# A change to a kernel

A Trainium2 kernel in raw Bass. Each change is traced through the code before it is run; then its result is given, and at the end why.

## The inputs

From the reference program:

~~~python
kernel_name = 'mk_macaron_d1_jaxref_r4_9a4957'
~~~

The reference program's inputs, by name, type and shape:

~~~text
L0_attn_x: float32 [4, 1024, 256]
L0_attn_ln_w: float32 [256]
L0_attn_ln_b: float32 [256]
L0_attn_W_in: float32 [256, 1120]
L0_attn_conv_w: float32 [4, 1, 544]
L0_attn_conv_b: float32 [544]
L0_attn_A_log: float32 [64]
L0_attn_Dp: float32 [64]
L0_attn_dt_bias: float32 [64]
L0_attn_rms_w: float32 [512]
L0_attn_W_out: float32 [512, 256]
L0_ffn_router_w: float32 [8, 256]
L0_ffn_w1: float32 [8, 256, 512]
L0_ffn_w2: float32 [8, 512, 256]
~~~

## The kernel

This version passes the check below. Parts that the changes do not touch are left out, as marked.

~~~python
import math
from contextlib import ExitStack
import concourse.bass as bass
from concourse import mybir
F32, F16, U8 = mybir.dt.float32, mybir.dt.float16, mybir.dt.uint8
U32, I32 = mybir.dt.uint32, mybir.dt.int32
ALU = mybir.AluOpType
ACT = mybir.ActivationFunctionType
AX = mybir.AxisListType
ds = bass.ds
P = 128
B, T, D = 4, 1024, 256
E, HID = 8, 512
QT = P // B
NT = B * T // P
KD, KH = D // P, HID // P
HT = NT // 2
UNIT = 64
CAP = UNIT * P
NS = 48
WSCALE = 64.0
WN = E * KD * HID
# ... lines 23 to 25 left out
DI, DS_, DC, NH = 512, 16, 4, 64
HP = DI // NH
NB = DI // P
C_ID, C_HALF, C_QM, C_IOTA, C_ECAP, C_TAB, C_OCT, C_TOK, C_PAD, C_UNIT = range(10)
GT_, NG = 4, 8
HG = NG // 2
PACK = 8
PHASES = (((4, 24), (6, 8), (8, 39)), ((3, 16), (5, 16), (6, 8), (8, 31)))
OLD = (4, 5)
TILES = (2 * NT * P + E * (P - 1)) // P
LT = -(-TILES // PACK) * PACK
# ... lines 37 to 49 left out
def settled(r):
    i = [groups for groups, _ in PHASES[r]].index(OLD[r]) + 1
    left = 2 * OLD[r] * GT_ + E - 1 - first_tile(r, i)
    for _, n in PHASES[r][i:-1]:
# ... lines 54 to 66 stand in the diff
A_LOG_MAX = 88.0
LOG1P = ((0.4144192636013031, -0.962152361869812, 0.0742628201842308),
         (0.45970457792282104, -0.6549577116966248, 0.5710303783416748),
# ... lines 70 to 73 left out
V_LNW, V_LNB, V_CW, V_CB, V_RMS, V_DTB, V_DP, V_AL = range(8)
# ... lines 75 to 78 left out
def slot_of(r, s):
    return r * LT + s
# ... lines 81 to 86 left out
def takes(r, s):
    return sum(1 for m in TILE_AT if m % NTAKE == 0 and m <= slot_of(r, s))
# ... lines 89 to 92 left out
    def link(self, ins):
        self.n += 1
        ins.then_inc(self.sem, 1)
        self.eng.wait_ge(self.sem, self.n)
def build(nc, a, out):
    with ExitStack() as ctx:
        def sb(name, shape, dt=F32):
            return ctx.enter_context(nc.sbuf_tensor(name, shape, dt))
        def sem(name):
            return ctx.enter_context(nc.semaphore(name))
        banks = [ctx.enter_context(nc.psum_tensor(f"bank{i}", [P, 512], F32)) for i in range(6)]
# ... lines 104 to 106 left out
        weights = sb("weights", [P, 4 * 2 * WN], U8)
        halves = [weights[:, i * 2 * WN:(i + 1) * 2 * WN].bitcast(F16) for i in range(4)]
        w1, w2 = dict(zip("hl", halves[0:2])), dict(zip("hl", halves[2:4]))
        X = sb("X", [P, NT * D])
# ... lines 111 to 113 left out
        def const(i, n=None):
            return cst[:, C_OFF[i]:C_OFF[i] + (n or C_W[i])]
        ident = const(C_ID)
        ident16, before16, ones16, upto16, past16, chunk16 = (cst16[:, i * P:(i + 1) * P] for i in range(6))
        mv = sb("mv", [P, 2 * NT])
# ... lines 119 to 125 stand in the diff
        lake = sb("lake", [P, LAKE])
        used = [0]
        def carve(cols, dt=F32, rows=P, of=arena):
            n = cols * (1 if dt != F16 else 0) or cols // 2
            at, used[0] = used[0], used[0] + n
            assert used[0] <= (ARENA if of is arena else LAKE), used[0]
            v = of[0:rows, at:at + n]
            return v if dt == F32 else v.bitcast(dt)
# ... lines 134 to 137 left out
        drow32 = [carve(GT_ * ROW // 2, of=lake) for p in range(2)]
        xT = [carve(2 * 2 * D, F16, of=lake) for p in range(2)]
        drow32 += [carve(GT_ * ROW // 2, of=lake) for p in range(2)]
        drow = [t.bitcast(F16) for t in drow32]
# ... lines 142 to 145 left out
        ixf = sb("ixf", [P, 2 * GT_])
# ... lines 147 to 149 left out
        ed = [sb(f"ed{p}", [P, GT_]) for p in range(2)]
        den = sb("den", [P, GT_])
        rk = sb("rk", [P, GT_ * E])
        prod = sb("prod", [P, 2 * GT_ * E])
        counted = [sb(f"counted{p}", [P, E]) for p in range(2)]
# ... lines 155 to 163 stand in the diff
        ntf = sb("ntf", [P, 2 * E])
        avail = sb("avail", [P, 2 * E])
# ... lines 166 to 173 left out
        tabe = sb("tabe", [P, LT])
        tabi = sb("tabi", [1, LT // 2], I32)
        octf = sb("octf", [1, NS + NS // PACK])
# ... lines 177 to 184 stand in the diff
        hl = [carve(HID, F16) for p in range(HB)]
        ysb = [carve(D) for p in range(YB)]
        experts_end = used[0]
# ... lines 188 to 195 stand in the diff
        bd = carve(NH * B * HP)
        GT = carve(DI)
        xo = [carve(D), sb("xo", [P, D])]
        used[0] = experts_end
        diagD = carve(DI)
        upto = carve(QT * P, F16)
# ... lines 202 to 245 left out
        def S(name):
            if name not in s:
                s[name] = sem(name)
            return s[name]
        def hold(eng, name):
            eng.sem_inc(S(f"held_{name}"), 1)
        def until(routing, label):
            for at in routing:
                if at == label:
# ... lines 255 to 262 stand in the diff
        ov = out.rearrange("b (k t) d -> k b t d", t=QT)
        NCHUNK = E
# ... lines 265 to 287 left out
        def weight_part(k):
            n, j = k // 2, k % 2
            w, at = (w1, w2)[n // NCHUNK], (n % NCHUNK) * 1024 + j * 512
            return n, w["h"][:, at:at + 512], w["l"][:, at:at + 512], stage[n % NSTAGE][:, j * 512:(j + 1) * 512]
        def split_high(act, k):
            n, hi, lo, raw = weight_part(k)
            act.wait_ge(S(f"stage_in{n % NSTAGE}"), 16 * (n // NSTAGE + 1))
            act.activation(hi, raw, ACT.Copy, scale=WSCALE).then_inc(S("high_done"), 1)
# ... lines 296 to 302 left out
        def route_dve(dve, r, chain):
            g0 = r * NG
            if r == 0:
# ... lines 306 to 308 left out
                dve.scalar_tensor_tensor(out=by_half[:, :, 1], in0=rw[:, :].rearrange("p (c e) -> p c e", e=E), scalar=WSCALE,
                                         in1=by_half[:, :, 0], op0=ALU.mult, op1=ALU.subtract).then_inc(S("rw_low"), 1)
            def start_count():
                dve.tensor_copy(counted[0][:, :], const(C_ECAP)).then_inc(S("counted"), 1)
            def stats(g):
# ... lines 314 to 324 left out
                dve.tensor_scalar(row(var, g, GT_), v, EPS, None, ALU.add).then_inc(S("var"), 1)
            def norm(g):
                dve.wait_ge(S("rstd"), g0 + g + 1)
# ... lines 328 to 334 left out
            def low(g):
                d = drow[g % HG].rearrange("p (j c) -> p j c", c=ROW)
                for h in range(2):
                    q = 2 * g0 + pair(g, h)
                    dve.wait_ge(S("hi"), q + 1)
                    dve.tensor_tensor(d[:, 2 * h:2 * h + 2, D:2 * D], xh[q % 4].rearrange("p (j c) -> p j c", c=D),
                                      d[:, 2 * h:2 * h + 2, 0:D], ALU.subtract).then_inc(S("lo"), 1)
            oh4 = oh[:, :].rearrange("p (j two e) -> p j two e", two=2, e=E)
            rk4 = rk[:, :].rearrange("p (j e) -> p j e", e=E)
            pr4 = prod[:, :].rearrange("p (j two e) -> p j two e", two=2, e=E)
            def choose(g):
                dve.wait_ge(S("logit_ps"), 2 * g0 + pair(g, 1) + 1)
# ... lines 347 to 352 left out
                dve.tensor_tensor(dm[g % 2][:, :], top[:, :, 1], top[:, :, 0], ALU.subtract).then_inc(S("dm"), 1)
# ... lines 354 to 357 left out
                chain.link(dve.tensor_tensor(oh[:, :].rearrange("p (c e) -> p c e", e=E),
                                          const(C_IOTA).unsqueeze(1).to_broadcast([P, 2 * GT_, E]),
                                          ixf[:, :].unsqueeze(2).to_broadcast([P, 2 * GT_, E]), ALU.is_equal))
                chain.link(dve.tensor_tensor(ohb[g % 2][:, :].rearrange("p (j e) -> p j e", e=E), oh4[:, :, 0], oh4[:, :, 1],
                                          ALU.add))
# ... lines 363 to 368 stand in the diff
                                          counted[p][:, :].unsqueeze(1).to_broadcast([P, GT_, E]), ALU.add))
# ... lines 370 to 390 stand in the diff
                two = groups > OLD[r]
                cols, j = -(-n // PACK) * PACK, 2 * E if two else E
                dve.wait_ge(S("counted"), r * (NG + 1) + groups + 1)
                chain.link(dve.tensor_tensor(cnt[:, 0:E], counted[groups % 2][:, :], const(C_ECAP), ALU.subtract))
                if last:
                    dve.tensor_copy(padi[:, :], counted[0][0:1, :]).then_inc(S("pad"), 1)
# ... lines 397 to 458 left out
            if r:
                dve.wait_ge(S("m_intra"), NT)
            norm(0)
            low(0)
            for g in range(NG):
# ... lines 464 to 476 left out
                if r == 0 and g == HG:
                    for k in range(2 * NCHUNK, 2 * NCHUNK + 6):
                        split_low(dve, k)
                if g + 1 < NG:
                    low(g + 1)
# ... lines 482 to 489 stand in the diff
                        split_low(dve, k)
                if r == 0 and g == HG:
# ... lines 492 to 494 left out
                    for late in range(HG + 2, NG):
                        stats(late)
                    yield ("stats", NG - 1)
# ... lines 498 to 504 stand in the diff
            if r == 0:
                act.wait_ge(S("const_in"), 48)
                by_half = rwf[:, :].rearrange("p (c two e) -> p c two e", two=2, e=E)
                act.activation(by_half[:, :, 0], rw[:, :].rearrange("p (c e) -> p c e", e=E), ACT.Copy, scale=WSCALE)\
                    .then_inc(S("rw_high"), 1)
            def turned_rows(g):
                for h in range(2):
# ... lines 512 to 515 left out
                    act.activation(xT[h][:, :], banks[h][:, :].bitcast(F16), ACT.Copy).then_inc(S("xt"), 1)
            def rows(g):
                d = drow[g % HG].rearrange("p (j c) -> p j c", c=ROW)
                if g0 + g >= HG:
                    act.wait_ge(S(f"scat_{g % HG}"), 16 * 2 * GT_ * ((g0 + g) // HG))
# ... lines 521 to 528 left out
            def ratio(g):
                act.wait_ge(S("dm"), g0 + g + 1)
                act.activation(ed[g % 2][:, :], dm[g % 2][:, :], ACT.Exp, scale=1.0 / WSCALE).then_inc(S("ed"), 1)
# ... lines 532 to 552 left out
        def route_pe(pe, r):
            g0 = r * NG
# ... lines 555 to 557 left out
            def turned_rows(g):
                for h in range(2):
# ... lines 560 to 563 left out
                    to = banks[h][:, :].bitcast(F16)
                    for x in range(2):
                        for c in range(2 * KD):
                            at = (2 * h + x) * ROW + c * P
# ... lines 568 to 570 left out
            def logits(g):
                for h in range(2):
                    q = 2 * g0 + pair(g, h)
                    pe.wait_ge(S("xt"), q + 1)
                    if g0 + g:
                        pe.wait_ge(S("ohb"), g0 + g)
# ... lines 577 to 583 left out
            def ranks(g):
                pe.wait_ge(S("ohb"), g0 + g + 1)
                if g0 + g:
                    pe.wait_ge(S("slot"), g0 + g)
                o, to = ohb[g % 2], rank_ps
# ... lines 589 to 597 left out
            for g in range(NG):
                ranks(g)
                yield ("ranks", g)
                if g == 0 and r:
                    pe.wait_ge(S("m_GT"), NT)
                    pe.wait_ge(S("m_x"), NT)
# ... lines 604 to 608 left out
        def route_pool(pool, r):
            g0 = r * NG
# ... lines 611 to 613 left out
            def power_of(g):
                pool.wait_ge(S("var"), g0 + g + 1)
                hold(pool, "pool")
                pool.tensor_tensor(row(rstd, g, GT_), row(var, g, GT_), row(mhalf, g, GT_), ALU.pow).then_inc(S("rstd"), 1)
            def spare():
                hold(pool, "pool")
                for i in range(SPARE):
                    pool.dma_start(disp[E * CAP + i * P:E * CAP + (i + 1) * P, :], zrow[:, :]).then_inc(S("spare"), 16)
            power_of(0)
            power_of(1)
            yield ("power", 1)
            if r == 0:
                pool.memset(zrow[:, :], 0.0).then_inc(S("zrow_set"), 1)
# ... lines 627 to 633 stand in the diff
                if g + 2 < (NG if r else HG + 2):
                    power_of(g + 2)
                    yield ("power", g + 2)
                pool.wait_ge(S("slot"), g0 + g + 1)
                pool.wait_ge(S("lo"), 2 * g0 + pair(g, 1) + 1)
                pool.wait_ge(S("tok"), g0 + g + 1)
                hold(pool, "pool")
# ... lines 641 to 647 stand in the diff
                        power_of(late)
                    yield ("power", NG - 1)
        def pads(eng, r, experts):
            eng.wait_ge(S("zrow_set"), 2)
            eng.wait_ge(S("pad"), r + 1)
            for e in experts:
                at = eng.value_load(padi[0:1, e:e + 1], min_val=0, max_val=(E - 1) * CAP + NT * P)
                eng.dma_start(disp[ds(at, P), :], zrow[:, :]).then_inc(S("padded"), 16)
        def sent(eng, r, groups):
            for j in range(HG):
                uses = len(range(j, r * NG + groups, HG))
                if uses:
                    eng.wait_ge(S(f"scat_{j}"), 16 * 2 * GT_ * uses)
        def padded(eng, r):
            eng.wait_ge(S("padded"), 16 * E * (r + 1))
            eng.wait_ge(S("spare"), 16 * SPARE)
        COMBINE_AT, LOAD_AT, STORE_AT = 53, 57, 58
        EARLY = TILES - COMBINE_AT
# ... lines 666 to 673 left out
        def pool_tail(r, s):
            return s >= last_first(r) + XIN
        def rows_in(r, s):
            m = slot_of(r, s)
            return sum(16 if pool_tail(*TILE_AT[j]) else 32 for j in TILE_AT if j <= m and j % XIN == m % XIN)
        def tails_in(r, s):
# ... lines 680 to 686 stand in the diff
                i = phase_of(r, s)
                if s == first_tile(r, i):
# ... lines 689 to 691 left out
                at = first_row(sp, words, r, s)
# ... lines 693 to 698 left out
                was = before(XIN, r, s)
                if was:
# ... lines 701 to 710 stand in the diff
                    if s == LOAD_AT:
                        all_stored(sp, number(r, settled(r)))
                    n = TILES - LOAD_AT
                    for k in range((s - LOAD_AT) * EARLY // n, (s - LOAD_AT + 1) * EARLY // n):
# ... lines 715 to 721 left out
        def experts_store(pool, r, routing, turns=()):
            until(routing, ("sent", 3, 2 * GT_ - 1) if r else ("power", NG - 1))
            words = {}
            for s in range(TILES):
                n = number(r, s)
                if s + XIN < TILES and pool_tail(r, s + XIN):
                    if s == last_first(r):
                        pool.wait_ge(S("table"), phase_no(r, len(PHASES[r]) - 1) + 1)
                        padded(pool, r)
                        sent(pool, r, NG)
                    at = first_row(pool, words, r, s + XIN)
# ... lines 733 to 739 stand in the diff
                hold(pool, "pool")
                place = slot_of(r, s) % NIDX
                pool.indirect_dma_start(ychosen, bass.IndirectOffsetOnAxis(ap=didx[:, place:place + 1], axis=0),
                                        ysb[n % YB][:, :], None).then_inc(S(f"yst_{n % YB}"), 16)
# ... lines 744 to 752 left out
        def experts_pe(pe, r, routing, turns=()):
            until(routing, ("logits", 4) if r else ("turned", 5))
            words = {}
# ... lines 756 to 774 left out
            def up(s):
                n, at = number(r, s), slot_of(r, s) % XIN
                pe.wait_ge(S(f"xin_{at}"), rows_in(r, s))
# ... lines 778 to 790 left out
            def down(s):
                n = number(r, s)
                pe.wait_ge(S("hl"), n + 1)
                if n >= 2:
                    pe.wait_ge(S("ysb"), n - 1)
# ... lines 796 to 815 left out
        def down_ps(n):
            return banks[4 + n % 2][:, 0:D]
        ACT_AT = ({1: ("rows", 6), 2: ("ratio", 5), 4: ("turned", 6), 8: ("rows", 7), 9: ("ratio", 6), 11: ("turned", 7),
                   14: ("ratio", 7)},
# ... lines 820 to 826 stand in the diff
            def relu(s):
                n = number(r, s)
# ... lines 829 to 833 left out
                act.activation(hr[n % 2][:, :], up_ps(n)[:, :], ACT.Relu, scale=1.0 / WSCALE).then_inc(S("hr"), 1)
# ... lines 835 to 838 left out
            def yout(s):
                n = number(r, s)
# ... lines 841 to 847 stand in the diff
                if s >= 2:
                    yout(s - 2)
                if s in ACT_AT[r]:
                    until(routing, ACT_AT[r][s])
                if s in ACT_TURNS and r == 0:
# ... lines 853 to 866 left out
        def experts_dve(dve, r, routing, chain, turns=()):
            def take(s0):
                w = min(NTAKE, TILES - s0)
                if pool_tail(r, s0):
                    dve.wait_ge(S(f"tail_in{slot_of(r, s0) // NTAKE % 2}"), tails_in(r, s0))
                for s in range(s0, s0 + w):
                    if not pool_tail(r, s):
                        dve.wait_ge(S(f"xin_{slot_of(r, s) % XIN}"), rows_in(r, s))
                    was = before(NIDX, r, s)
                    if was:
# ... lines 877 to 888 stand in the diff
                if n >= 2:
                    dve.wait_ge(S("hl"), n - 1)
                dve.tensor_tensor(hq[n % 2][:, :], hr[n % 2][:, :], hr[n % 2][:, :], ALU.mult).then_inc(S("hq"), 1)
# ... lines 892 to 895 left out
                dve.tensor_tensor(hl[n % HB][:, :], hq[n % 2][:, :], hh[n % HB][:, :], ALU.subtract).then_inc(S("hl"), 1)
            until(routing, ("place", 3) if r else ("split",))
            for s in range(TILES):
                low(number(r, s))
                if s % NTAKE == 1:
                    take(s - 1)
                if s in DVE_AT[r]:
                    until(routing, DVE_AT[r][s])
                if s in DVE_TURNS and r == 0:
# ... lines 905 to 934 stand in the diff
            for b in range(B):
                act.dma_start(out[b].rearrange("(k t) d -> t k d", t=QT)[:, g * n:(g + 1) * n, :],
                              X[b * QT:(b + 1) * QT, g * n * D:(g + 1) * n * D].rearrange("t (k d) -> t k d", d=D))\
# ... lines 938 to 956 left out
        def after(eng, name, count):
            if count > 0:
                eng.wait_ge(S(name), count)
        def inside(k):
            return 0 <= k < NT
# ... lines 962 to 969 left out
        def mamba_dve(dve, routing, chain):
# ... lines 971 to 976 left out
            for n in range(3):
# ... lines 978 to 981 left out
                dve.tensor_tensor(rest_of_bias[:, :], rest_of_bias[:, :], part, ALU.subtract).then_inc(S("m_one"), 1)
# ... lines 983 to 991 left out
            dve.tensor_scalar(negA[:, :], negA[:, :], -1.0, None, ALU.mult).then_inc(S("m_negA"), 1)
            dve.wait_ge(S("m_negA"), 1)
            def stats(k):
                dve.wait_ge(S("m_xsum"), 32 * (k + 1))
# ... lines 996 to 999 left out
                dve.tensor_scalar(ma[:, 9:10], ma[:, 7:8], 1.0 + EPS, EPS * EPS, ALU.mult, ALU.add).then_inc(S("m_va"), 1)
            def norm(k):
                dve.wait_ge(S("m_ra"), k + 1)
                after(dve, "m_xm", k)
                dve.tensor_scalar(xn[:, :], Xk(k), ma[:, 6:7], ma[:, 11:12], ALU.subtract, ALU.mult).then_inc(S("m_xn"), 1)
                dve.tensor_scalar(ma[:, 12:13], ma[:, 10:11], 1.0, None, ALU.add).then_inc(S("m_shift"), 1)
# ... lines 1006 to 1130 left out
        def mamba_pool(pool, routing):
# ... lines 1132 to 1146 left out
            def add_out(k):
                pool.wait_ge(S("m_x"), k + 1)
                pool.wait_ge(S("m_xm"), k + 1)
                pool.dma_start(Xk(k), xo[k % 2][:, :], accum_op=ALU.add).then_inc(S("m_xout"), 16)
            def add_carried(k):
                pool.wait_ge(S("m_yd"), k + 1)
                pool.wait_ge(S("m_yi"), k + 1)
                pool.dma_start(yi[k % 2][:, :], yc[:, :], accum_op=ALU.add).then_inc(S("m_car"), 16)
            def add_state(k):
                pool.wait_ge(S("m_hn"), k + 1)
                pool.wait_ge(S("m_Hd"), k + 1)
                pool.dma_start(Hs[:, :], hn[:, :], accum_op=ALU.add).then_inc(S("m_state"), 16)
            def add_turned(k):
                p = k % 2
                pool.wait_ge(S("m_yw"), 64 * (k + 1))
# ... lines 1162 to 1170 stand in the diff
                if inside(i + 3):
                    add_choice(i + 3, 0)
                    yield ("choice", i + 3, 0)
# ... lines 1174 to 1190 left out
                if i == NT:
                    until(routing, ("sent", 0, 2 * GT_ - 1))
# ... lines 1193 to 1201 stand in the diff
                sp.wait_ge(S("m_dtx"), k + 1)
                after(sp, "m_intra", k)
# ... lines 1204 to 1206 left out
            def move(k):
# ... lines 1208 to 1211 left out
                for j in range(4):
                    sp.dma_start(whole.rearrange("(b t) (j c) -> j t b c", b=B, j=4)[j],
# ... lines 1214 to 1230 stand in the diff
            act.wait_ge(S("m_in"), 16 * 6)
            act.wait_ge(S("m_alog"), 2)
            act.activation(negA[:, :], negA[:, :], ACT.Exp).then_inc(S("m_expA"), 1)
            act.wait_ge(S("table"), len(PHASES[0]))
# ... lines 1235 to 1246 stand in the diff
                act.activation(ee[:, :], sums_ps, ACT.Exp, scale=1.0 / ASCALE).then_inc(S("m_ee"), 1)
            def decays(k, g):
# ... lines 1249 to 1256 left out
            def turned_gate(k):
                act.wait_ge(S("m_GTp"), k + 1)
                after(act, "m_o", k)
                act.activation(GT[:, :], banks[1][:, :], ACT.Copy).then_inc(S("m_GT"), 1)
            def gate_in(k):
# ... lines 1262 to 1264 left out
                act.activation(tz[:, :], banks[3][:, :], ACT.Tanh, scale=0.5).then_inc(S("m_tz"), 1)
            def shifted(k):
                act.wait_ge(S("m_shift"), 2 * (k + 1))
                act.activation(Xk(k), Xk(k), ACT.Identity, scale=ma[:, 12:13], bias=ma[:, 13:14]).then_inc(S("m_xm"), 1)
            def normed(k):
                act.wait_ge(S("m_xT"), k + 1)
                after(act, "m_z", k - 1)
                for c in range(KD):
                    m = act.activation(xnT[k % 2][:, c * P:(c + 1) * P], banks[0][:, c * P:(c + 1) * P], ACT.Identity,
                                       scale=vc(V_LNW, c, 1), bias=vc(V_LNB, c, 1))
                m.then_inc(S("m_xnT"), 1)
            def out_of_heads(k):
                after(act, "m_yw", 64 * k)
                act.wait_ge(S("m_intra"), k + 1)
                act.activation(y1[:, :].rearrange("t (b r e) -> t r b e", b=B, e=HP),
                               banks[6][:, :].rearrange("t (r b e) -> t r b e", b=B, e=HP), ACT.Copy).then_inc(S("m_y1"), 1)
            def tanh_conv(k):
# ... lines 1282 to 1285 left out
                act.activation(th[:, :], cv[k % 2][:, :], ACT.Tanh, scale=0.5).then_inc(S("m_th"), 1)
            def steps(k):
# ... lines 1288 to 1290 left out
                act.activation(v_[:, :], v_ps, ACT.Copy).then_inc(S("m_v"), 1)
                act.wait_ge(S("m_abs"), 2 * k + 1)
                act.activation(e_[:, :], vabs[:, :], ACT.Exp, scale=-1.0).then_inc(S("m_abs"), 1)
            def factors(k):
# ... lines 1295 to 1304 left out
            def channels_bc(k):
# ... lines 1306 to 1310 left out
                act.activation(taps(p, DC - 1, QT)[:, NB], banks[2][:, 0:P].rearrange("p (b t) -> p b t", t=QT),
                               ACT.Copy).then_inc(S("m_Ub"), 1)
            def channels(k):
# ... lines 1314 to 1317 left out
                for j in range(NB):
                    act.activation(cv[p][:, j * P:(j + 1) * P], banks[1][:, j * P:(j + 1) * P], ACT.Identity,
                                   scale=vc(V_CW, j * DC + DC - 1, 1), bias=vc(V_CB, j, 1))
                act.activation(taps(p, DC - 1, QT)[:, 0:NB], banks[1][:, :].rearrange("p (j b t) -> p j b t", b=B, t=QT),
                               ACT.Copy).then_inc(S("m_U"), 1)
            def high_log(k):
                act.wait_ge(S("m_log"), k + 1)
                after(act, "m_Lp", 4 * (k - 1))
                act.activation(a16[k % 2][:, 0:NH], a_[:, :], ACT.Copy).then_inc(S("m_high"), 1)
            def spread_c(k):
                act.wait_ge(S("m_g"), k + 1)
                after(act, "m_inter", k - 1)
                act.activation(cm[k % 2][:, :], bc[k % 2][B * DS_:, :], ACT.Copy).then_inc(S("m_cm"), 1)
            def finish(k):
# ... lines 1332 to 1334 left out
                act.activation(xo[k % 2][:, :], banks[5][:, 0:D], ACT.Identity, scale=mss[:, 2:3]).then_inc(S("m_x"), 1)
            def skipped(k):
                act.wait_ge(S("m_xdp"), k + 1)
                after(act, "m_G", k - 1)
                act.activation(yi[k % 2][:, :], banks[3][:, :], ACT.Copy).then_inc(S("m_yd"), 1)
            def state(k):
                act.wait_ge(S("m_sp"), k + 1)
                after(act, "m_state", 16 * k)
                act.activation(hn[:, :], banks[7][:, 0:DI // 2], ACT.Copy).then_inc(S("m_hn"), 1)
            def turned_b(k):
                act.wait_ge(S("m_cbp"), k + 1)
                act.wait_ge(S("m_cb"), k + 1)
                act.activation(bt[k % 2][:, :], bt_ps, ACT.Copy).then_inc(S("m_bt"), 1)
            for i in range(FIRST, LAST):
                if inside(i):
# ... lines 1350 to 1358 stand in the diff
                    decays(i, 3)
                if inside(i - 1):
# ... lines 1361 to 1610 left out
def constants():
# ... lines 1612 to 1614 left out
    same = p // QT == q // QT
    parts = {
        C_ID: p == q,
        C_HALF: np.where(p < B * DS_, 0.25, 0.5) * (p % (B * DS_) // DS_ == q // QT),
        C_QM: p % QT <= np.arange(QT)[None, :],
        C_IOTA: np.broadcast_to(np.arange(E)[None, :], (P, E)),
# ... lines 1621 to 1627 stand in the diff
    }
    c32 = np.concatenate([np.asarray(parts[i], np.float32) for i in range(len(C_W))], axis=1)
    c16 = np.concatenate([p == q, p < q, np.ones((P, P), bool), same & (p <= q), same & (p > q),
                          p // QT == q % (B * DS_) // DS_], axis=1).astype(np.float16)
    s_, t = np.arange(P)[None, None, :], np.arange(QT)[None, :, None]
    r_ = np.arange(P)[:, None, None]
    upto = (r_ // QT == s_ // QT) & (r_ > s_) & (r_ % QT <= t)
    return np.ascontiguousarray(c32), c16, upto.reshape(P, QT * P).astype(np.float16)
def kernel(**inputs):
# ... lines 1637 to 1640 left out
    c32, c16, upto = constants()
# ... lines 1642 to 1664 left out
~~~

## The check

Each version is built for the chip and then run in the instruction-level simulator with its race detector on. The run must end, and the outputs must be finite and agree with the reference within bounds. A version can fail by a data race, a semaphore race, a deadlock, NaN or inf, wrong values, a read of memory that it has not written, or a refusal by the build. The simulator fills memory that was never written with NaN and refuses most reads of bytes that still belong to an earlier tile. The race detector takes semaphore waits and drains, with what follows from them, as order. Queue order serves between TensorE's matmuls and transposes, except in the row-tile case below; on another engine it does not order a compute instruction's write after an earlier compute instruction's read, whatever the distance. It also counts as data races, when nothing orders them, two engines on one PSUM bank and 32-partition quadrant, reads included; two matmuls from different row tiles of one tiling mode into one bank and quadrant; and two Pool instructions in which different Q7 cores both read or both write the same 16 partitions, the cores being counted from each operand's start partition. A wait on an engine's compute instruction covers its earlier compute instructions. Most reads of SBUF or PSUM bytes last written under another tensor's name are refused, padding included.

## Change 1, to the kernel above

~~~diff
--- before.py
+++ after.py
@@ -54,13 +54,14 @@
         left -= min(max(left - E, 0), n)
     return last_first(r) + left
 XIN, YB, HB = 8, 3, 3
-ROW = 2 * D + 6
+TAIL = 5
+ROW = 2 * D + 2 * TAIL
 SPARE = TILES - 2 * NT
 NTAKE = 4
 NIDX, NYL = 20, 8
 NSTAGE = 8
 XTH_FREE = 2 * (NSTAGE + 3)
-ARENA, LAKE = 8984, 8952
+ARENA, LAKE = 9000, 8952
 CLAMP = -110.0
 DOWN = 2.0 ** -20
 ASCALE = 128.0
@@ -119,7 +120,7 @@
         var = sb("var", [P, NT])
         rstd = sb("rstd", [P, NT])
         mhalf = sb("mhalf", [P, NT])
-        disp = nc.dram_tensor("disp", (E * CAP + SPARE * P, ROW), F16, kind="Internal").ap()
+        disp = nc.dram_tensor("disp", (E * CAP + SPARE * P, ROW // 2), F32, kind="Internal").ap()
         turned_y = nc.dram_tensor("turned_y", (2 * P, DI), F32, kind="Internal").ap()
         ychosen = nc.dram_tensor("ychosen", (2 * NT * P + 2 * P * LT, D), F32, kind="Internal").ap()
         arena = sb("arena", [P, ARENA])
@@ -155,9 +156,9 @@
         slotf = sb("slotf", [P, 2 * GT_])
         sloti = [sb(f"sloti{p}", [P, 2 * GT_], U32) for p in range(4)]
         didx = sb("didx", [P, NIDX], U32)
-        place = [sb(f"place{p}", [P, 3 * NTAKE]) for p in range(2)]
-        wts = sb("wts", [P, 2 * NT])
-        zrow = sb("zrow", [P, ROW], F16)
+        place = [sb(f"place{p}", [P, 4 * NTAKE]) for p in range(2)]
+        share = sb("share", [P, NIDX])
+        zrow = sb("zrow", [P, ROW // 2])
         cnt = sb("cnt", [P, 2 * E])
         padi = sb("padi", [1, E], I32)
         nti = sb("nti", [P, 2 * E], I32)
@@ -177,8 +178,8 @@
         octi = sb("octi", [1, LT // PACK], I32)
         used[0] = 0
         xTh = [carve(4 * P, F16) for p in range(XIN)]
-        tails = carve(XIN * 3)
-        xtail = [tails[:, p * 3:(p + 1) * 3].bitcast(F16) for p in range(XIN)]
+        tails = carve(XIN * TAIL)
+        xtail = [tails[:, p * TAIL:(p + 1) * TAIL] for p in range(XIN)]
         hr = [carve(HID) for p in range(2)]
         hq = [carve(HID) for p in range(2)]
         hh = [carve(HID, F16) for p in range(HB)]
@@ -188,8 +189,8 @@
         used[0] = 0
         stage = [carve(1024) for p in range(NSTAGE)]
         used[0] = 0
-        yl = [carve(2 * D, of=lake) for p in range(NYL)]
-        yg = [sb(f"yg{p}", [P, 2 * D]) for p in range(2)]
+        yls = carve(NYL * 2 * D, of=lake)
+        yl = [yls[:, p * 2 * D:(p + 1) * 2 * D] for p in range(NYL)]
         st = sb("st", [P, 6 * GT_])
         used[0] = 0
         R = carve(NH * QT)
@@ -255,8 +256,6 @@
                     return
         def Xk(k):
             return X[:, ds(k * D, D)] if not isinstance(k, int) else X[:, k * D:(k + 1) * D]
-        def tail(t):
-            return t[:, 2 * D:ROW].bitcast(F32)
         def row(t, k, n):
             return t[:, ds(k * n, n)]
         xv = a["x"].rearrange("b (k t) d -> k b t d", t=QT)
@@ -363,6 +362,9 @@
                 dve.sem_inc(S("ohb"), 1)
             def place_rows(g):
                 p, ranks = g % 2, rank_ps
+                words = drow32[g % HG].rearrange("p (j c) -> p j c", c=ROW // 2)
+                dve.wait_ge(S("ed"), g0 + g + 1)
+                dve.tensor_scalar(den[:, :], ed[p][:, :], 1.0, 2.0 * WSCALE, ALU.add, ALU.mult)
                 dve.wait_ge(S("rank_ps"), g0 + g + 1)
                 dve.wait_ge(S("counted"), r * (NG + 1) + g + 1)
                 chain.link(dve.tensor_tensor(rk4, ranks[:, 0:GT_ * E].rearrange("p (j e) -> p j e", e=E),
@@ -370,21 +372,14 @@
                 dve.tensor_tensor(counted[1 - p][:, :], counted[p][:, :], ranks[:, GT_ * E:(GT_ + 1) * E], ALU.add)\
                     .then_inc(S("counted"), 1)
                 for x in range(2):
-                    m = dve.tensor_tensor(pr4[:, :, x], oh4[:, :, x], rk4, ALU.mult)
-                chain.link(m)
-                chain.link(dve.tensor_reduce(slotf[:, :], prod[:, :].rearrange("p (c e) -> p c e", e=E), AX.X, ALU.add))
+                    dve.tensor_tensor(pr4[:, :, x], oh4[:, :, x], rk4, ALU.mult)
                 if g0 + g >= HG:
                     dve.wait_ge(S(f"scat_{g % HG}"), 16 * 2 * GT_ * ((g0 + g) // HG))
-                first = drow32[g % HG].rearrange("p (j c) -> p j c", c=ROW // 2)[:, :, D + 2]
-                chain.link(dve.tensor_copy(first, ixf[:, :].rearrange("p (j two) -> p j two", two=2)[:, :, 0]))
+                chain.link(dve.reciprocal(words[:, :, D + 3], den[:, :]))
+                dve.tensor_tensor(words[:, :, D + 4], words[:, :, D + 3], ed[p][:, :], ALU.mult)
+                dve.tensor_copy(words[:, :, D + 2], ixf[:, :].rearrange("p (j two) -> p j two", two=2)[:, :, 0])
+                chain.link(dve.tensor_reduce(slotf[:, :], prod[:, :].rearrange("p (c e) -> p c e", e=E), AX.X, ALU.add))
                 dve.tensor_copy(sloti[g % HG][:, :], slotf[:, :]).then_inc(S("slot"), 1)
-            def weights_of(g):
-                p = g % 2
-                dve.wait_ge(S("ed"), g0 + g + 1)
-                wt = wts[:, :].rearrange("p (k two) -> p k two", two=2)[:, g * GT_:(g + 1) * GT_]
-                chain.link(dve.tensor_scalar(den[:, :], ed[p][:, :], 1.0, 2.0 * WSCALE, ALU.add, ALU.mult))
-                chain.link(dve.reciprocal(wt[:, :, 0], den[:, :]))
-                dve.tensor_tensor(wt[:, :, 1], wt[:, :, 0], ed[p][:, :], ALU.mult).then_inc(S("wts"), 1)
             def table(i):
                 groups, n = PHASES[r][i]
                 last, at = groups == NG, first_tile(r, i)
@@ -482,8 +477,6 @@
                     yield ("low", g + 1)
                 if not ahead:
                     place_rows(g)
-                if g:
-                    weights_of(g - 1)
                 yield ("place", g)
                 if r == 0 and g < HG:
                     for k in range(g * 4, g * 4 + 4):
@@ -498,7 +491,6 @@
                 for i, (groups, _) in enumerate(PHASES[r]):
                     if groups == g + 1:
                         yield from table(i)
-            weights_of(NG - 1)
         logit_ps, rank_ps = banks[2][:, 0:GT_ * 2 * E], banks[3][:, 0:(GT_ + 1) * E]
         def route_act(act, r):
             g0 = r * NG
@@ -627,7 +619,7 @@
                 pool.wait_ge(S("zrow_set"), 1)
                 pool.wait_ge(S("const_in"), 48)
                 hold(pool, "pool")
-                pool.tensor_copy(tail(zrow)[:, 0:2], const(C_TOK)[:, 2 * NT:]).then_inc(S("zrow_set"), 1)
+                pool.tensor_copy(zrow[:, D:D + 2], const(C_TOK)[:, 2 * NT:]).then_inc(S("zrow_set"), 1)
                 pool.wait_ge(S("zrow_set"), 2)
                 spare()
             for g in range(NG):
@@ -641,7 +633,7 @@
                 for i in range(2 * GT_):
                     j = i // 2
                     pool.indirect_dma_start(disp, bass.IndirectOffsetOnAxis(ap=sloti[g % HG][:, i:i + 1], axis=0),
-                                            drow[g % HG][:, j * ROW:(j + 1) * ROW], None).then_inc(S(f"scat_{g % HG}"), 16)
+                                            drow32[g % HG][:, j * (ROW // 2):(j + 1) * (ROW // 2)], None).then_inc(S(f"scat_{g % HG}"), 16)
                     yield ("sent", g, i)
                 if r == 0 and g == HG:
                     for late in range(HG + 2, NG):
@@ -680,7 +672,7 @@
             b = slot_of(r, s) // NTAKE
             return sum(16 for j in TILE_AT if j // NTAKE <= b and j // NTAKE % 2 == b % 2 and pool_tail(*TILE_AT[j]))
         SP_TURNS = {26: ("weights", "wo"), 28: ("weights", "wz"), 30: ("weights", "wx"), 32: ("weights", "wbc"), 33: ("weights", "wdt"),
-                    34: ("weights", None), 50: ("load", 0), 51: ("load", 1), 58: ("load", 2), 66: ("load", 3)}
+                    34: ("weights", None)}
         def experts_sync(sp, r, turns=()):
             words = {}
             for s in range(TILES):
@@ -701,10 +693,10 @@
                     sp.wait_ge(S("up"), number(*was) + 1)
                     sp.wait_ge(S("didx"), takes(*was))
                 x = slot_of(r, s) % XIN
-                sp.dma_start(xTh[x].rearrange("p (c t) -> p c t", t=P), disp[ds(at, P), 0:2 * D], transpose=True)\
+                sp.dma_start(xTh[x].rearrange("p (c t) -> p c t", t=P), disp[ds(at, P), 0:D].bitcast(F16), transpose=True)\
                     .then_inc(S(f"xin_{x}"), 16)
                 if not pool_tail(r, s):
-                    sp.dma_start(xtail[x], disp[ds(at, P), 2 * D:ROW]).then_inc(S(f"xin_{x}"), 16)
+                    sp.dma_start(xtail[x], disp[ds(at, P), D:]).then_inc(S(f"xin_{x}"), 16)
                 if s in SP_TURNS and r == 0:
                     until(turns, SP_TURNS[s])
                 if r and s >= LOAD_AT:
@@ -733,7 +725,7 @@
                     pool.wait_ge(S("didx"), takes(*before(XIN, r, s + XIN)))
                     hold(pool, "pool")
                     x = slot_of(r, s + XIN) % XIN
-                    pool.dma_start(xtail[x], disp[ds(at, P), 2 * D:ROW])\
+                    pool.dma_start(xtail[x], disp[ds(at, P), D:])\
                         .then_inc(S(f"tail_in{slot_of(r, s + XIN) // NTAKE % 2}"), 16)
                 pool.wait_ge(S("didx"), takes(r, s))
                 pool.wait_ge(S("ysb"), n + 1)
@@ -820,7 +812,7 @@
                   {1: ("rows", 5), 2: ("ratio", 4), 4: ("turned", 5), 9: ("rows", 6), 10: ("ratio", 5), 11: ("turned", 6),
                    15: ("rows", 7), 16: ("ratio", 6), 17: ("turned", 7), 20: ("ratio", 7)})
         PADS_AT = (20, 28)
-        ACT_TURNS = {44: ("setup",), 50: ("choices", 0), 52: ("choices", 1), 59: ("shifted", 0), 61: ("normed", 0), 64: ("factors", 0),
+        ACT_TURNS = {44: ("setup",), 59: ("shifted", 0), 61: ("normed", 0), 64: ("factors", 0),
                      65: ("channels", 0), 67: ("high", 0), 70: ("sums", 0), 73: ("shifted", 1), 75: ("normed", 1), 77: ("tanh", 0)}
         def experts_act(act, r, routing, turns=()):
             until(routing, ("turned", 4) if r else ("turned", 5))
@@ -841,7 +833,9 @@
                 act.wait_ge(S("down"), n + 1)
                 if n >= YB:
                     act.wait_ge(S(f"yst_{n % YB}"), 16 * (n // YB))
-                act.activation(ysb[n % YB][:, :], down_ps(n), ACT.Copy).then_inc(S("ysb"), 1)
+                act.wait_ge(S("didx"), takes(r, s))
+                place = slot_of(r, s) % NIDX
+                act.activation(ysb[n % YB][:, :], down_ps(n), ACT.Identity, scale=share[:, place:place + 1]).then_inc(S("ysb"), 1)
             for s in range(TILES + 2):
                 if s < TILES:
                     relu(s)
@@ -877,12 +871,14 @@
                         n = number(*was)
                         dve.wait_ge(S(f"yst_{n % YB}"), 16 * (n // YB + 1))
                 m = slot_of(r, s0)
-                x = tails.rearrange("p (s c) -> p s c", c=3)[:, m % XIN:m % XIN + w]
+                x = tails.rearrange("p (s c) -> p s c", c=TAIL)[:, m % XIN:m % XIN + w]
                 pl = place[m // NTAKE % 2]
-                other, at, pad = pl[:, 0:w], pl[:, NTAKE:NTAKE + w], pl[:, 2 * NTAKE:2 * NTAKE + w]
-                chain.link(dve.tensor_tensor(other, x[:, :, 2], tabe[:, s0:s0 + w], ALU.not_equal))
-                chain.link(dve.tensor_tensor(at, x[:, :, 0], other, ALU.add))
+                same, at, pad, first = (pl[:, i * NTAKE:i * NTAKE + w] for i in range(4))
+                chain.link(dve.tensor_tensor(same, x[:, :, 2], tabe[:, s0:s0 + w], ALU.is_equal))
+                dve.tensor_tensor(at, x[:, :, 0], same, ALU.subtract)
+                dve.tensor_tensor(first, x[:, :, 3], same, ALU.mult)
                 chain.link(dve.tensor_tensor(pad, x[:, :, 1], const(C_PAD)[:, s0:s0 + w], ALU.mult))
+                dve.tensor_tensor(share[:, m % NIDX:m % NIDX + w], first, x[:, :, 4], ALU.max)
                 dve.tensor_tensor(didx[:, m % NIDX:m % NIDX + w], at, pad, ALU.add).then_inc(S("didx"), 1)
             def low(n):
                 dve.wait_ge(S("hr"), n + 1)
@@ -905,30 +901,33 @@
                     until(turns, DVE_TURNS[s])
                 if r and s >= COMBINE_AT:
                     combine(dve, s - COMBINE_AT)
-        def chosen(k):
+        def both_chosen(k):
             return ychosen[ds(k * (2 * P), 2 * P), :].rearrange("(p j) d -> p (j d)", j=2)
+        def chosen(k, j):
+            return ychosen[k * 2 * P:(k + 1) * 2 * P, :].rearrange("(p j) d -> j p d", j=2)[j]
         def all_stored(eng, tiles):
             for p in range(YB):
                 eng.wait_ge(S(f"yst_{p}"), 16 * len(range(p, tiles, YB)))
         def combine_load(sp, k):
             if k >= NYL:
                 sp.wait_ge(S("yl_used"), k - NYL + 1)
-            sp.dma_start(yl[k % NYL], chosen(k)).then_inc(S(f"yl_{k % NYL}"), 16)
+            sp.dma_start(yl[k % NYL], both_chosen(k)).then_inc(S(f"yl_{k % NYL}"), 16)
         def combine_sync(sp):
             all_stored(sp, 2 * TILES)
             for k in range(EARLY, NT):
                 combine_load(sp, k)
-        def combine(dve, k):
-            y = yl[k % NYL]
-            dve.wait_ge(S(f"yl_{k % NYL}"), 16 * (k // NYL + 1))
-            dve.scalar_tensor_tensor(out=Xk(k), in0=y[:, 0:D], scalar=row(wts, 2 * k, 1), in1=Xk(k),
-                                     op0=ALU.mult, op1=ALU.add).then_inc(S("xhalf"), 1)
-            dve.wait_ge(S("xhalf"), k + 1)
-            dve.scalar_tensor_tensor(out=Xk(k), in0=y[:, D:2 * D], scalar=row(wts, 2 * k + 1, 1), in1=Xk(k),
-                                     op0=ALU.mult, op1=ALU.add).then_inc(S("yl_used"), 1)
+        def combine(dve, k, n=1):
+            m = k % NYL
+            for i in range(k, k + n):
+                dve.wait_ge(S(f"yl_{i % NYL}"), 16 * (i // NYL + 1))
+            y = yls[:, m * 2 * D:(m + n) * 2 * D].rearrange("p (k two d) -> p k two d", two=2, d=D)
+            to = X[:, k * D:(k + n) * D].rearrange("p (k d) -> p k d", d=D)
+            dve.tensor_tensor(to, to, y[:, :, 0], ALU.add).then_inc(S("xhalf"), n)
+            dve.wait_ge(S("xhalf"), k + n)
+            dve.tensor_tensor(to, to, y[:, :, 1], ALU.add).then_inc(S("yl_used"), n)
         def combine_dve(dve):
-            for k in range(EARLY, NT):
-                combine(dve, k)
+            for k in range(EARLY, NT, 2):
+                combine(dve, k, 2)
         def store_rows(act, g):
             n = NT // 8
             act.wait_ge(S("yl_used"), n * (g + 1))
@@ -1162,9 +1161,10 @@
                 pool.wait_ge(S("m_car"), 16 * (k + 1))
                 pool.dma_start(yi[p][:, :], turned_y[p * P:(p + 1) * P, :], accum_op=ALU.add).then_inc(S("m_sum"), 16)
             def add_choice(k, j):
-                pool.wait_ge(S("m_yg"), 2 * k + j + 1)
+                if k == 0 and j == 0:
+                    all_stored(pool, settled(0))
                 after(pool, "m_xsum", 16 * (2 * k + j))
-                pool.dma_start(Xk(k), yg[k % 2][:, j * D:(j + 1) * D], accum_op=ALU.add).then_inc(S("m_xsum"), 16)
+                pool.dma_start(Xk(k), chosen(k, j), accum_op=ALU.add).then_inc(S("m_xsum"), 16)
             for i in range(FIRST, LAST):
                 if inside(i):
                     add_carried(i)
@@ -1193,9 +1193,6 @@
                 if inside(i - 1):
                     add_out(i - 1)
         def mamba_sync(sp):
-            def load(k):
-                after(sp, "m_xsum", 32 * (k - 1))
-                sp.dma_start(yg[k % 2][:, :], chosen(k)).then_inc(S(f"yg_{k % 2}"), 16)
             def spread(k):
                 if k == 0:
                     sp.wait_ge(S("m_zeroed"), 2)
@@ -1214,17 +1211,13 @@
                                  y1[j * QT:(j + 1) * QT, :].rearrange("t (b c) -> t b c", b=B)).then_inc(S("m_yw"), 16)
             yield from mamba_load(sp)
             sp.wait_ge(S("stage_used"), 4 * NCHUNK)
+            sp.dma_start(upto[:, :], a["upto"]).then_inc(S("m_upto"), 16)
             yield ("weights", None)
-            sp.dma_start(upto[:, :], a["upto"]).then_inc(S("m_upto"), 16)
-            all_stored(sp, settled(0))
             for i in range(FIRST, LAST):
                 if i == OVER:
                     all_stored(sp, TILES)
                 if inside(i):
                     move(i)
-                if inside(i + 5):
-                    load(i + 5)
-                    yield ("load", i + 5)
                 if inside(i + 1):
                     spread(i + 1)
         def mamba_act(act, routing):
@@ -1235,12 +1228,6 @@
             for j in range(HG):
                 act.wait_ge(S(f"scat_{j}"), 16 * 2 * GT_ * 2)
             yield ("setup",)
-            def choices(k):
-                p = k % 2
-                act.wait_ge(S(f"yg_{p}"), 16 * (k // 2 + 1))
-                for j in range(2):
-                    act.activation(yg[p][:, j * D:(j + 1) * D], yg[p][:, j * D:(j + 1) * D], ACT.Identity,
-                                   scale=row(wts, 2 * k + j, 1)).then_inc(S("m_yg"), 1)
             def sums(k):
                 act.wait_ge(S("m_ep"), k + 1)
                 after(act, "m_Hd", k)
@@ -1350,9 +1337,6 @@
                     skipped(i)
                     decays(i, 0)
                     decays(i, 1)
-                if inside(i + 4):
-                    choices(i + 4)
-                    yield ("choices", i + 4)
                 if inside(i):
                     state(i)
                     decays(i, 2)
@@ -1621,7 +1605,7 @@
         C_ECAP: np.broadcast_to(CAP * np.arange(E)[None, :], (P, E)),
         C_TAB: np.broadcast_to(np.arange(NS)[None, :], (P, NS)),
         C_OCT: np.broadcast_to(float(E) ** (np.arange(NS)[None, :] % PACK), (P, NS)),
-        C_TOK: np.stack([2 * (p + P * np.arange(NT + 1)[None, :]), (p >= 0) & (np.arange(NT + 1)[None, :] == NT)],
+        C_TOK: np.stack([2 * (p + P * np.arange(NT + 1)[None, :]) + 1, (p >= 0) & (np.arange(NT + 1)[None, :] == NT)],
                         axis=2).reshape(P, -1),
         C_PAD: np.broadcast_to(2 * P * np.arange(LT)[None, :], (P, LT)),
         C_UNIT: np.broadcast_to(UNIT * np.arange(E + 1)[None, :], (P, E + 1)),
~~~

### Trace

1. The diff, in order.
- Constants: `TAIL = 5`, ROW 518 to 522, ARENA 8984 to 9000.
- `disp` becomes F32 with ROW//2 = 261 columns.
- `place` has four parts, `share` replaces `wts`, and `zrow` is F32.
- `tails` has 5 words per slot. `yls` is one carve and `yg` goes.
- `tail()` is removed.
- `place_rows` computes both weights into words D+3 and D+4. `weights_of` and semaphore "wts" go.
- Scatter and tail loads use F32 views, and the transpose a bitcast to F16.
- SP_TURNS and ACT_TURNS lose the load and choices entries.
- `yout` waits on "didx" and scales by `share`.
- `take` computes `same`, `first` and `share`.
- `combine` becomes plain adds over n tiles.
- `add_choice` reads `ychosen` directly. `load` and `choices` go, and the `upto` DMA moves ahead of a yield.
- C_TOK gets +1.

2. Space. The expert carve in words is xTh 8*256 = 2048, tails 40, hr 1024, hq 1024, hh 768, hl 768, ysb 768, giving 6440. With diagD 512 and upto 2048 the sum is 9000, exactly ARENA. In the lake each `drow32` is 4*522//2 = 1044, so four take 4176, and xT adds 1024, giving 5200. `yls` takes 4096. Further lake carves are left out, so the limit 8952 cannot be checked fully. Growth there is 32 words. Elsewhere SBUF shrinks, as `yg` frees 4096 bytes.

3. Row contents. Does the scatter of 261 words read unwritten words? Words 0 to 255 are the F16 high and low halves, and D and D+1 come under "tok". D+2, D+3 and D+4 are written in `place_rows` before the `sloti` copy that increments "slot". The pool waits on "slot", and that wait covers the earlier DVE instructions. `zrow` is fully memset, then D:D+2 is set. `disp[..., D:]` has 261-256 = 5 words, matching `xtail`. The transpose source 0:256 bitcast to F16 is 512 columns of a 2-byte dtype, which the Trainium skill's DMA page requires for a transpose.

4. Order inside `place_rows`. `den` is written unlinked, but the linked `rk4` add follows, so the reciprocal sees it. The reciprocal is linked, which also covers both `pr4` products. Then D+4 reads D+3, and the reduce reads `prod`. The reduce is linked before `sloti`. The next group's `den` write follows several links after the reciprocal read. The `drow32` writes come after the "scat" wait. `ed[p]` is rewritten by ratio(g+2) after dm(g+2), a later DVE increment than place(g). These close.

5. Values. Row x0 is 2t+1. `same` = 1 for the first expert gives 2t, and otherwise the row is 2t+1, as before. `first` = w0*same. `share` = max(first, w1). With dm = top1 - top0 at most 0, ed is at most 1 and w1 = w0*ed is at most w0. The first choice therefore gives w0 and the second gives max(0, w1) = w1. A padding row has x3 = x4 = 0 and gets share 0. For expert 0 a padding row lands at x0-1, as the old `not_equal` form gave. The factor 1/(2*WSCALE) is kept inside w0.

6. `take` and `share` order. The link on `pad` covers `at` and `first`. `share` is written before the `didx` instruction that increments. `yout` waits for takes(r, s), so the [P,1] fp32 scale is ready. Can `share` be overwritten early at slot m+20? The take waits on the "yst" of the tile 20 earlier, which follows its "ysb", which follows the scale read. Closed. `place` parts are reused two takes later, with links between.

7. Does the new "didx" wait in `yout` make a cycle? ACT at s=2 does relu(2), yout(0), and needs take(0). DVE does that at s=1 after low(1), which needs relu(1), already issued. Middle: yout(36) at ACT s=38 needs take(36) at DVE s=37. Last: take(68) at s=69 has w=3, and yout(68) is at ACT s=70. Take(68) needs pool tail loads issued at pool s=60..62, behind stores up to 61, whose takes are earlier. No cycle, unless a DVE turn ahead of a take needs a later ACT turn. DVE_AT is left out.

8. The "ed" wait in `place_rows(g)`. ACT order is rows(g+1), ratio(g), turned(g+1). On DVE, low(g+1) waits on "hi" from rows(g+1) and normally precedes place(g), so ratio(g) is next on ACT and needs only dm(g). In round 1 DVE starts from place(3), while ACT has run past ratio(3) to turned(4). For later groups ratio(7) sits at ACT s=14 (round 0) or 20 (round 1), and ACT there needs DVE to have done low of about s-2. The `ahead` branch and DVE_AT are left out, so a deadlock is not excluded, but no printed line makes one.

9. `add_choice`. settled(0): left = 32+7-24 = 15, minus min(7, 8) = 8, so 32+8 = 40 tiles. The pool waits for those stores before choice 0. Formerly SP's load gave the same requirement through "m_yg". What covers choices k of 16 and up, from groups 4 to 7? No printed line gives the pool itself a second wait. SP waits all_stored(TILES) at i == OVER, ahead of the moves that come after it. The old load(i+5) had to be covered for k=16, so OVER is at most 11. The pool's `add_turned(k)` waits "m_yw" 64*(k+1), incremented by move(k). add_choice(16) comes at pool i=13, after the wait for move(12). The order is therefore transitive.

10. Do round 1 stores overwrite `ychosen` under these reads? "m_xsum" is awaited by DVE `stats(k)`, then norm and ACT `shifted` lead to "m_xm", on which the pool waits in `add_out`. Ordered. Serial adds on X wait 16*(2k+j). Shape: "(p j) d -> j p d" [j] is [128, 256], row 2(p+128k)+j. F32 accumulation issued from the pool is the legal SWDGE form.

11. `upto` now loads earlier, at SP s=34. "stage_used" 32 is awaited first, so stages 6 and 7 (words 6144 to 8191) are free, and experts end at 6440.

12. `combine`. EARLY = 71-53 = 18. Pairs (18,19) to (30,31) start at even m, so m+2 is at most 8. Load 26 needs yl_used 19, and the first pair brings 20. "xhalf" is awaited between the two adds. The last store needs 32, reached. One question is `then_inc(..., 2)` on DVE. The Trainium skill's overview says compute semaphores go by 1, and nothing printed shows a build refusing 2.

13. Weighing. Every printed dependency closes. Remaining doubts are ranked: the "ed" wait against the unseen DVE_AT (a hang), the step of 2 on a compute semaphore, and the lake total (both a build refusal). The riskiest new access is the pool's direct read of `ychosen` for k of 16 and up, closed by SP's `all_stored(sp, TILES)` and the pool's `m_yw` wait. The forecast is a pass.

Verdict before the run: it passes the check (chance of passing: 70 in 100).

### Result

The version passed the check. It also gave the right result on a Trainium2 chip.

## Why change 1 passed

A near version produced NaN or inf:

~~~text
NonfiniteError: zrow has 8 nonfinite elements, 0.011973180076628351%
~~~

From that version to this one (the hunks that bear on the fault; one other is left out):

~~~diff
--- before.py
+++ after.py
@@ -121,5 +121,5 @@
         rstd = sb("rstd", [P, NT])
         mhalf = sb("mhalf", [P, NT])
-        disp = nc.dram_tensor("disp", (E * CAP + SPARE * P, ROW), F16, kind="Internal").ap()
+        disp = nc.dram_tensor("disp", (E * CAP + SPARE * P, ROW // 2), F32, kind="Internal").ap()
         turned_y = nc.dram_tensor("turned_y", (2 * P, DI), F32, kind="Internal").ap()
         ychosen = nc.dram_tensor("ychosen", (2 * NT * P + 2 * P * LT, D), F32, kind="Internal").ap()
@@ -159,5 +159,5 @@
         place = [sb(f"place{p}", [P, 4 * NTAKE]) for p in range(2)]
         share = sb("share", [P, NIDX])
-        zrow = sb("zrow", [P, ROW], F16)
+        zrow = sb("zrow", [P, ROW // 2])
         cnt = sb("cnt", [P, 2 * E])
         padi = sb("padi", [1, E], I32)
@@ -180,5 +180,5 @@
         xTh = [carve(4 * P, F16) for p in range(XIN)]
         tails = carve(XIN * TAIL)
-        xtail = [tails[:, p * TAIL:(p + 1) * TAIL].bitcast(F16) for p in range(XIN)]
+        xtail = [tails[:, p * TAIL:(p + 1) * TAIL] for p in range(XIN)]
         hr = [carve(HID) for p in range(2)]
         hq = [carve(HID) for p in range(2)]
@@ -257,6 +257,4 @@
         def Xk(k):
             return X[:, ds(k * D, D)] if not isinstance(k, int) else X[:, k * D:(k + 1) * D]
-        def tail(t):
-            return t[:, 2 * D:ROW].bitcast(F32)
         def row(t, k, n):
             return t[:, ds(k * n, n)]
@@ -622,5 +620,5 @@
                 pool.wait_ge(S("const_in"), 48)
                 hold(pool, "pool")
-                pool.tensor_copy(tail(zrow)[:, 0:2], const(C_TOK)[:, 2 * NT:]).then_inc(S("zrow_set"), 1)
+                pool.tensor_copy(zrow[:, D:D + 2], const(C_TOK)[:, 2 * NT:]).then_inc(S("zrow_set"), 1)
                 pool.wait_ge(S("zrow_set"), 2)
                 spare()
@@ -636,5 +634,5 @@
                     j = i // 2
                     pool.indirect_dma_start(disp, bass.IndirectOffsetOnAxis(ap=sloti[g % HG][:, i:i + 1], axis=0),
-                                            drow[g % HG][:, j * ROW:(j + 1) * ROW], None).then_inc(S(f"scat_{g % HG}"), 16)
+                                            drow32[g % HG][:, j * (ROW // 2):(j + 1) * (ROW // 2)], None).then_inc(S(f"scat_{g % HG}"), 16)
                     yield ("sent", g, i)
                 if r == 0 and g == HG:
@@ -696,8 +694,8 @@
                     sp.wait_ge(S("didx"), takes(*was))
                 x = slot_of(r, s) % XIN
-                sp.dma_start(xTh[x].rearrange("p (c t) -> p c t", t=P), disp[ds(at, P), 0:2 * D], transpose=True)\
+                sp.dma_start(xTh[x].rearrange("p (c t) -> p c t", t=P), disp[ds(at, P), 0:D].bitcast(F16), transpose=True)\
                     .then_inc(S(f"xin_{x}"), 16)
                 if not pool_tail(r, s):
-                    sp.dma_start(xtail[x], disp[ds(at, P), 2 * D:ROW]).then_inc(S(f"xin_{x}"), 16)
+                    sp.dma_start(xtail[x], disp[ds(at, P), D:]).then_inc(S(f"xin_{x}"), 16)
                 if s in SP_TURNS and r == 0:
                     until(turns, SP_TURNS[s])
@@ -728,5 +726,5 @@
                     hold(pool, "pool")
                     x = slot_of(r, s + XIN) % XIN
-                    pool.dma_start(xtail[x], disp[ds(at, P), 2 * D:ROW])\
+                    pool.dma_start(xtail[x], disp[ds(at, P), D:])\
                         .then_inc(S(f"tail_in{slot_of(r, s + XIN) // NTAKE % 2}"), 16)
                 pool.wait_ge(S("didx"), takes(r, s))
~~~

The easiest break is in how the row tail is typed. The tail holds fp32 words: token, pad flag, expert and two weights. The change adds 1 to the token in C_TOK, so a pad row's token becomes 8193 + 2p (NT = 32, so 2*(p + 4096) + 1). In fp32 at 2^13 the last bit is worth 2^-10, so the low halfword is ((2p + 1) << 10) mod 65536. Read as F16, its exponent is all ones when (2p + 1) mod 32 = 31, that is p = 15, 31, ..., 127: 8 partitions, each an infinity. The old even token could never give this.

The near version held these words in `zrow = sb("zrow", [P, ROW], F16)` and wrote them through `tail(zrow)`. Its message counts 8 nonfinite elements, and 8 of 128*522 = 66816 is the printed 0.01197 percent.

This version has `zrow = sb("zrow", [P, ROW // 2])` and `zrow[:, D:D + 2]`, so each word is judged as the finite fp32 it is. F32 `disp`, `drow32` and `xtail` keep token and weight words typed so in the scatter and tail loads. Only columns 0:D, true F16 halves, are bitcast for the transpose. The rule, that the finiteness test judges a read in the dtype of the view through which it is made (here `zrow[:, :]`, with no bitcast), fits the message. The arithmetic comes from the code.

The trace in hindsight. The forecast was right. Steps 3 and 5 carry most of the verdict: row contents and share values close. But step 3 treats the F32 views only as shapes and dtypes, and step 5 follows the +1 only as a number. Neither asks what the token's low halfword is as F16, which is the risk the near version met. Step 13 names the direct `ychosen` read as riskiest instead.

Steps 7 and 8 leave DVE_AT and `ahead` open, step 2 the lake total, and step 12 the increment of 2; the pass settles that none of these fails. Step 9 infers the bound on OVER and uses the unprinted place of `add_turned`. Step 3 relies on the unprinted writer behind "tok".

To carry over. When a change alters fp32 values that an instruction or a DMA reads through an F16 view, work out their halfwords as F16: a finite word, here 8193 + 2p at p = 15, can hold an infinity that the simulator's finiteness test reports.
